# A change to a kernel

A Trainium2 kernel in raw Bass. Each change is traced through the code before it is run; then its result is given, and at the end why.

## The inputs

From the reference program:

~~~python
kernel_name = 'mk_decoder_preln_d2_seqx_r8_c05b1f'
~~~

The reference program's inputs, by name, type and shape:

~~~text
x: float32 [4, 256, 256]
ctx_512: float32 [4, 256, 64]
L0_attn_log_decay: float32 [16]
L0_attn_Wq: float32 [256, 256]
L0_attn_Wk: float32 [256, 256]
L0_attn_Wv: float32 [256, 256]
L0_attn_Wo: float32 [256, 256]
L0_attn_Wg1: float32 [256, 16]
L0_attn_Wg2: float32 [16, 256]
L0_attn_norm_w: float32 [256]
L0_xattn_W: float32 [1, 128]
L0_xattn_b: float32 [1]
L0_ffn_gate_w: float32 [16, 256]
L0_ffn_w1: float32 [16, 352, 256]
L0_ffn_w2: float32 [16, 256, 176]
L0_ffn_shared_w1: float32 [704, 256]
L0_ffn_shared_w2: float32 [256, 352]
L1_attn_wq: float32 [256, 256]
L1_attn_wk: float32 [256, 256]
L1_attn_wv: float32 [256, 256]
L1_attn_wo: float32 [256, 256]
L1_xattn_Wq: float32 [2048, 256]
L1_xattn_w_kc_q: float32 [16, 128, 192]
L1_xattn_w_kc_kv: float32 [16, 128, 64]
L1_xattn_W_qr: float32 [16, 192, 64]
L1_xattn_W_kr: float32 [16, 64, 64]
L1_xattn_Wo: float32 [256, 2048]
L1_ffn_gate_w: float32 [16, 256]
L1_ffn_w13: float32 [16, 352, 256]
L1_ffn_w2: float32 [16, 256, 176]
L1_ffn_sw13: float32 [704, 256]
L1_ffn_sw2: float32 [256, 352]
~~~

## The kernel

This version passes the check below. Parts that the changes do not touch are left out, as marked.

~~~python
from contextlib import ExitStack
import numpy as np
import concourse.bass as bass
from concourse import mybir
F32 = mybir.dt.float32
F32R = mybir.dt.float32r
BF16 = mybir.dt.bfloat16
ALU = mybir.AluOpType
ACT = mybir.ActivationFunctionType
AX = mybir.AxisListType.X
P = 128
D = 256
NB, SEQ = 4, 256
TILES = NB * SEQ // P
KD = D // P
HEADS, HD = 16, 16
EPS = 1e-5
NEG = -1e30
HALF = 512
# ... lines 20 to 28 left out
def pack_layout():
    at, n = {}, 0
    for name, width in (("wq", 4 * D), ("kcq", 4 * XQ), ("qrT", 2 * 4 * LO), ("krT", 4 * XC), ("kckv", 4 * XC), ("woT", 4 * D)):
        at[name] = (n, n + width)
# ... lines 33 to 35 left out
def cx_layout():
    at, n = {}, 0
    for name, width in (("cosq", 3 * 2 * SEQ), ("sinq", 3 * 2 * SEQ), ("coskv", SEQ), ("sinkv", SEQ)):
        at[name] = (n, n + width)
# ... lines 40 to 42 left out
def const_layout():
    at, n = {}, 0
# ... lines 45 to 47 left out
        at[name] = (n, n + width)
# ... lines 49 to 51 left out
def build(nc, d, out):
    with ExitStack() as ctx:
        def sb(name, shape, dt=F32, c=ctx):
            return c.enter_context(nc.sbuf_tensor(name, shape, dt))
        def sem(name):
            return ctx.enter_context(nc.semaphore(name))
        ps = ctx.enter_context(nc.psum_tensor("ps", [P, 8, 512], F32))
        X = sb("X", [P, TILES, D])
        xn = sb("xn", [P, TILES, D])
        cst = sb("cst", [P, CONST_W])
        stats = sb("stats", [P, TILES, 6])
        mv = sb("mv", [P, TILES, 2])
        sd = sb("sd", [P, TILES])
        rstd = sb("rstd", [P, TILES])
        epsc = sb("epsc", [P, 1])
        identb = sb("identb", [P, 128], BF16)
        negqs = sb("negqs", [P, 128], BF16)
        def k(name):
            a, b = CONST[name]
            return cst[:, a:b]
        ident = k("ident")
# ... lines 73 to 81 stand in the diff
        kT = sb("kT", [P, 2, SEQ])
        wqkv1 = sb("wqkv1", [P, 5, KD, D])
        phase = ExitStack()
        with phase:
# ... lines 86 to 112 stand in the diff
        with phase:
            xTh = sb("xTh", [P, KD, 2, HALF], F32R, c=phase)
            xTl = sb("xTl", [P, KD, 2, HALF], F32R, c=phase)
# ... lines 116 to 126 left out
            router_w = sb("router_w", [P, KD, E], c=phase)
# ... lines 128 to 138 left out
            zeros = sb("zeros", [P, HALF], F32R, c=phase)
            y_sb = sb("y_sb", [P, 2, 2, HALF], c=phase)
        phase = ExitStack()
# ... lines 142 to 169 left out
        w0_loaded, w1_loaded, xb_loaded = map(sem, ("w0_loaded", "w1_loaded", "xb_loaded"))
# ... lines 171 to 177 left out
        sig_done, g1_ready, gate_ready, q_ready, k_ready, v_ready = map(sem, ("sig_done", "g1_ready", "gate_ready", "q_ready", "k_ready", "v_ready"))
        spread_ready = sem("spread_ready")
# ... lines 180 to 182 left out
        pe_o, og_ready, sq_ready, pe_ss, rms_ready, rec_ready, on_ready, pe_out = map(
            sem, ("pe_o", "og_ready", "sq_ready", "pe_ss", "rms_ready", "rec_ready", "on_ready", "pe_out"))
# ... lines 185 to 193 left out
        pad_ready = sem("pad_ready")
# ... lines 195 to 206 left out
        HALVES = 2 * NB
        SLOTS = 6
        FIRST = (4, 4)
# ... lines 210 to 217 stand in the diff
            return 7 if l else 2 * (b % 2) + 1
        UNITS = NB * GROUPS
        def xscore_bank(ab):
# ... lines 221 to 230 left out
        def _(sp):
            xf = d["x"].rearrange("b n d -> (b n) d").rearrange("(t p) d -> p t d", p=P)
            for b in range(NB):
                sp.dma_start(X[:, 2 * b:2 * b + 2, :], xf[:, 2 * b:2 * b + 2, :]).then_inc(x_loaded[b], 16)
            sp.dma_start(xb_l[:, :, :], d["xb_l"]).then_inc(xb_loaded, 16)
            sp.dma_start(xb_r[:, :, :], d["xb_r"]).then_inc(xb_loaded, 16)
            sp.dma_start(xb_b[:, :], d["xb_b"]).then_inc(xb_loaded, 16)
            sp.dma_start(cst[:, :], d["const"]).then_inc(const_loaded, 16)
# ... lines 239 to 245 stand in the diff
                stage = 2 + 3 * l
                W = d[f"ffn{l}"]
                sp.wait_ge(x_done, 8 * stage)
                sp.dma_start(router_w[:, :, :], d[f"gate{l}"]).then_inc(router_w_in, 16)
                for c in range(RING):
                    sp.dma_start(raw[:, c, :], W[c, :, :]).then_inc(raw_in[l][c], 16)
                with sp.Fori(0, CHUNKS // RING - 1) as i:
                    for u in range(RING):
                        c = i * RING + u
                        sp.wait_ge(w_lo[l], c + 1)
                        sp.dma_start(raw[:, u, :], W[bass.ds(c + RING, 1), :, :].rearrange("a p n -> p (a n)")).then_inc(raw_in[l][u], 16)
                if l == 0:
                    sp.wait_ge(x_done, 8 * 3)
                    for hg in range(2):
                        sp.dma_start(wx[:, hg, :], d["wx"][hg, :, :]).then_inc(wx_in[hg], 16)
                    sp.wait_ge(x_done, 8 * 4)
                    sp.dma_start(kvc[:, :, :, :], d["kvc"]).then_inc(kvc_in, 16)
                    kv_tables = CX["coskv"][0]
                    sp.dma_start(cx[:, kv_tables:], d["cx"][:, kv_tables:]).then_inc(kvc_in, 16)
                    sp.dma_start(cx[:, 0:kv_tables], d["cx"][:, 0:kv_tables]).then_inc(cx_in, 16)
                    for hg in range(2, GROUPS):
                        sp.wait_ge(merged_o_copied, hg - 1)
                        sp.dma_start(wx[:, hg % 2, :], d["wx"][hg, :, :]).then_inc(wx_in[hg % 2], 16)
            of = out.rearrange("b n d -> (b n) d").rearrange("(t p) d -> p t d", p=P)
            for b in range(NB):
                sp.wait_ge(x_done, 8 * 5 + 2 * b + 2)
                sp.dma_start(of[:, 2 * b:2 * b + 2, :], X[:, 2 * b:2 * b + 2, :]).then_inc(out_done, 16)
            sp.wait_ge(out_done, 16 * NB)
        @block.vector
        def _(v):
# ... lines 276 to 292 left out
            def normalise(n, b):
# ... lines 294 to 297 left out
                for t in (2 * b, 2 * b + 1):
                    v.tensor_scalar(xn[:, t, :], X[:, t, :], mv[:, t, 0:1], rstd[:, t:t + 1],
                                    ALU.subtract, ALU.mult).then_inc(norm_done, 1)
            def flat(x):
                return x.rearrange("p m s -> p (m s)")
            def project0(b):
                v.wait_ge(sig_done, 3 * b + 1)
                v.tensor_tensor(flat(qT[:, b]), ps[:, 0, :], sg[:, 0, :], ALU.mult).then_inc(q_ready, 1)
                v.wait_ge(sig_done, 3 * b + 2)
                v.scalar_tensor_tensor(flat(kE[:, b]), ps[:, 1, :], k("even"), sg[:, 1, :], ALU.mult, ALU.mult).then_inc(k_ready, 1)
                v.scalar_tensor_tensor(flat(kO[:, b]), ps[:, 1, :], k("odd"), sg[:, 1, :], ALU.mult, ALU.mult).then_inc(k_ready, 1)
                v.wait_ge(sig_done, 3 * b + 3)
# ... lines 310 to 316 stand in the diff
                    v.wait_ge(pe_f, 4 * b + j + 1)
                    if b >= 1:
                        v.wait_ge(q_ready if j < 2 else k_sum, 4 + b if j < 2 else b)
                    v.tensor_tensor(sg[:, j, :].rearrange("p (m s) -> p m s", m=2), ps[:, j, :].rearrange("p (m s) -> p m s", m=2),
                                    k(tab).unsqueeze(1).to_broadcast([P, 2, SEQ]), ALU.mult).then_inc(rope_done, 1)
            def reciprocals(b):
# ... lines 323 to 344 stand in the diff
                    v.tensor_tensor(X[:, 2 * b + t, :], X[:, 2 * b + t, :], ps[:, out_bank(l, b), 256 * t:256 * t + 256], ALU.add).then_inc(
                        x_done if l else x_part, 1)
            def bilinear(b):
                if b == 0:
                    v.wait_ge(xsig_ready, NB)
                for t in (2 * b, 2 * b + 1):
                    v.scalar_tensor_tensor(X[:, t, :], xsig[:, t, :], 0.6, X[:, t, :], ALU.mult, ALU.add).then_inc(xb_part, 1)
                for t in (2 * b, 2 * b + 1):
                    v.wait_ge(xb_part, t + 1)
                    v.wait_ge(norm_done, 2 * norm_seq(1, b) + t % 2 + 1)
                    v.scalar_tensor_tensor(X[:, t, :], xn[:, t, :], 1.0 - 0.6, X[:, t, :], ALU.mult, ALU.add).then_inc(x_done, 2)
            def decayed(u, j):
# ... lines 357 to 359 left out
                if j < 4:
                    h = 8 * (j // 2) + 2 * (2 * (u % 2) + j % 2)
                    v.tensor_tensor(P0[:, u % 2, j, :, :], bank.rearrange("p (e q) -> p e q", e=2), DT[:, h:h + 2, :], ALU.mult).then_inc(p_done, 1)
                else:
                    h = 2 * (2 * (u % 2) + j - 4)
                    v.tensor_tensor(P1[:, u % 2, j - 4::2, :, :], bank.rearrange("p (m e q) -> p m e q", m=2, e=2),
                                    DT[:, :, 0:128].rearrange("p (m h) q -> p m h q", m=2)[:, :, h:h + 2, :], ALU.mult).then_inc(p_done, 1)
            def row_max(u, j):
                n = SLOTS * u + j
                v.wait_ge(pe_s, SLOTS * HALVES + n + 1)
# ... lines 370 to 374 left out
            def copy_transposed(u, g):
                n = 4 * u + g
                v.wait_ge(pe_ta, n + 1)
                v.tensor_copy(P0[:, u % 2, g, :, :].rearrange("p e q -> p (e q)"), ps[:, 2 + n % 2, :]).then_inc(ta_copied, 1)
            def attention0():
# ... lines 380 to 382 left out
                for u in range(HALVES + 2):
                    b = u // 2 - 1
                    for j in range(SLOTS):
                        if u < HALVES:
# ... lines 387 to 401 stand in the diff
                        if b >= 1 and (u % 2, j) == (0, 1):
                            normalise(1, b - 1)
                        if b >= 1 and (u % 2, j) == (0, 4):
# ... lines 405 to 412 left out
            def attention1():
                for b in range(NB):
                    project1(b)
                for u in range(HALVES + 3):
                    for j in range(SLOTS):
                        if u < HALVES:
                            row_max(u, j)
                        if j < 4 and 1 <= u <= HALVES:
                            copy_transposed(u - 1, j)
                        if u >= 2 and u % 2 == 0:
# ... lines 423 to 425 left out
                            if b < NB and j == 2:
                                spread_reciprocals(b)
                            if b >= 1 and j == 3:
# ... lines 429 to 436 stand in the diff
            def experts(l):
                for kk in range(KD):
                    for hf in range(2):
# ... lines 440 to 447 left out
                lg = ps[:, 7, 0:TILES * E].rearrange("p (t e) -> p t e", t=TILES)
# ... lines 449 to 451 left out
                v.tensor_tensor(logits_s[:, :, :], lg, nmx[:, :].unsqueeze(2).to_broadcast([P, TILES, E]), ALU.add).then_inc(logits_shifted, 1)
# ... lines 453 to 458 left out
                v.tensor_tensor(prob[:, :, 0:E], exp_logits[:, :, :], softmax_den[:, 1, :].unsqueeze(2).to_broadcast([P, TILES, E]), ALU.mult).then_inc(router_steps, 1)
# ... lines 460 to 470 left out
                if l == 1:
# ... lines 472 to 477 left out
                    v.tensor_tensor(comb[:, :, 0:E], comb[:, :, 0:E], softmax_den[:, 1, :].unsqueeze(2).to_broadcast([P, TILES, E]), ALU.mult).then_inc(router_steps, 1)
                for i, last in blocks(v):
                    for u in range(2 * RING):
# ... lines 481 to 485 left out
                        else:
# ... lines 487 to 489 left out
                            v.tensor_tensor(shared_gate[:, u % 2, :], silu_g[:, u % 2, :], row_shares[:, u % 2, :], ALU.mult).then_inc(gated[l], 1)
                            v.wait_ge(gated[l], n + 1 - SHARED_N)
                        v.wait_ge(pe_up_part[l], n + 1)
                        v.tensor_tensor(weighted_h[:, u % 2, :], ps[:, 5 + u % 2, :], gate[:, u % 2, :], ALU.mult).then_inc(weighted[l], 1)
# ... lines 494 to 512 left out
            def cross():
                v.wait_ge(x_done, 8 * 4)
                def rope(w, j):
# ... lines 516 to 519 left out
                    v.tensor_tensor(r1[:, j, :], ps[:, n % 2, :], kx("cosq")[:, 512 * j:512 * j + 512], ALU.mult).then_inc(rope_products, 1)
                    v.tensor_tensor(r2[:, j, :], ps[:, n % 2, :], kx("sinq")[:, 512 * j:512 * j + 512], ALU.mult).then_inc(rope_products, 1)
                gm = k("gmask").rearrange("p (j e) -> p j e", j=3)
                for hg in range(GROUPS):
                    if hg == 2:
                        v.wait_ge(kvc_in, 32)
                        for j, tab in enumerate(("coskv", "sinkv")):
                            v.tensor_tensor(kvc[:, j, :, :], kvc[:, j, :, :], kx(tab).unsqueeze(1).to_broadcast([P, NB, SEQ]), ALU.mult).then_inc(kv_products, 1)
# ... lines 528 to 534 left out
                    for part in range(2):
                        v.wait_ge(pe_merged_s, 2 * hg + part + 1)
                        for piece, j, e in ((0, 0, 0), (0, 0, 1), (1, 1, 0), (2, 1, 1), (3, 2, 0), (3, 2, 1)):
                            col = XC * ((j + e) % 2)
                            v.tensor_scalar(merged_s[:, hg, part, piece, col:col + XC], ps[:, 4 + part, 128 * j + XC * e:128 * j + XC * e + XC],
                                            gm[:, j, e:e + 1], None, ALU.mult).then_inc(merged_s_copied, 1)
                v.wait_ge(pe_kv_tokens, 1)
                v.tensor_copy(kv_tok[:, :, :], ps[:, 7, :].rearrange("p (t c) -> p t c", t=TILES)).then_inc(kv_tokens_copied, 1)
# ... lines 543 to 546 left out
                def row_max(w, st):
                    v.wait_ge(pe_xscores, 2 * w + st + 1)
# ... lines 549 to 551 left out
                def normalise_probs(w, st):
                    v.wait_ge(xprobs_done, 2 * w + st + 1)
                    v.reciprocal(rsum[:, st, :, :], sums[:, st, :, :]).then_inc(sums_inverted, 1)
                    v.wait_ge(sums_inverted, 2 * w + st + 1)
# ... lines 556 to 594 left out
            v.memset(epsc[:, :], EPS).then_inc(eps_ready, 1)
# ... lines 596 to 598 left out
            v.tensor_copy(identb[:, :], ident).then_inc(setup_v, 1)
# ... lines 600 to 606 left out
        def _(a):
            def norm(n, b):
# ... lines 609 to 611 left out
                a.activation(sd[:, 2 * b:2 * b + 2], mv[:, 2 * b:2 * b + 2, 1], ACT.Sqrt, bias=epsc[:, 0:1]).then_inc(norm_sd, 1)
            def decay(heads):
                for h in heads:
                    a.activation(DT[:, h, :], k("dist"), ACT.Exp, scale=ld_bc[:, h:h + 1]).then_inc(dt_exp, 1)
            def transposed_tokens(i, b):
                a.wait_ge(pe_xt, i + 1)
                a.activation(xT4[:, :, b, :], ps[:, 7, :].rearrange("p (k s) -> p k s", k=KD), ACT.Copy).then_inc(xt_ready, 1)
            def attention0():
                transposed_tokens(0, 0)
                for b in range(NB):
# ... lines 622 to 624 left out
                    a.activation(sg[:, 0, :], ps[:, 0, :], ACT.Sigmoid).then_inc(sig_done, 1)
# ... lines 626 to 628 left out
                    a.activation(sg[:, 1, :], ps[:, 1, :], ACT.Sigmoid).then_inc(sig_done, 1)
                    a.wait_ge(pe_v, b + 1)
                    a.activation(sg[:, 2, :], ps[:, 2, :], ACT.Sigmoid).then_inc(sig_done, 1)
                    a.wait_ge(pe_g1, b + 1)
                    a.activation(g1S[:, b, :], ps[0:HD, 3, 0:SEQ], ACT.Copy).then_inc(g1_ready, 1)
                    if b < 2:
# ... lines 635 to 656 stand in the diff
                    if b + 1 < NB:
                        transposed_tokens(NB + b + 1, b + 1)
                    if b == 0:
# ... lines 660 to 675 stand in the diff
                            g = 2 * (j // 2)
                            a.activation(P1[:, (u - 1) % 2, g:g + 2, :, :].rearrange("p g e q -> p (g e q)"), ps[:, 7, :], ACT.Copy).then_inc(tb_copied, 1)
                        if u >= 4 and (u % 2, j) == (0, 1):
                            norm(4, u // 2 - 2)
            def probabilities(u, j):
                n = SLOTS * u + j
# ... lines 682 to 694 stand in the diff
                a.wait_ge(raw_in[l][slot], 16 * (turn + 1))
                a.activation(whi[:, slot, :], raw[:, slot, :], ACT.Copy).then_inc(w_hi[l], 1)
            def experts(l):
                for kk in range(KD):
                    for hf in range(2):
                        n = 2 * kk + hf
                        a.wait_ge(pe_ffn_xt, 4 * l + n + 1)
                        a.activation(xTh[:, kk, hf, :], ps[:, n, :], ACT.Copy).then_inc(xt_hi, 1)
                a.wait_ge(router_w_in, 16 * (l + 1))
                a.activation(router_wh[:, :, :], router_w[:, :, :], ACT.Copy).then_inc(router_w_hi, 1)
                a.activation(expert_rows[:, :], k("expert_rows")[0:64, :], ACT.Copy).then_inc(expert_rows_ready, 1)
                for c in range(2):
                    split_hi(l, c, c, 0)
                for hf in range(2):
                    a.wait_ge(pe_logits, 2 * l + hf + 1)
                    a.activation(logits_t[:, hf, :], ps[0:E, 4 + hf, :], ACT.Copy).then_inc(logits_copied, 1)
                a.wait_ge(logits_shifted, l + 1)
                a.activation(exp_logits[:, :, :], logits_s[:, :, :], ACT.Exp).then_inc(logits_exp, 1)
                for i, last in blocks(a):
                    for u in range(2 * RING):
# ... lines 715 to 719 left out
                        a.activation(h_hi[:, u % 2, :], weighted_h[:, u % 2, :], ACT.Copy).then_inc(act_hi[l], 1)
                        if isinstance(n, int) and n < 2:
                            a.wait_ge(pe_combine_t, 2 * l + n + 1)
                            a.wait_ge(ffn_filled, 2 * (l + 1))
                            a.activation(shares[0:E, n, :], ps[0:E, 7, :], ACT.Copy).then_inc(combine_hi, 1)
                        if isinstance(n, int) and 2 <= n < 4:
                            a.wait_ge(pe_row_shares, 2 * l + n - 1)
                            a.activation(row_shares[:, n - 2, :], ps[:, 7, :], ACT.Copy).then_inc(row_shares_copied, 1)
                        if u % 2 == 0 and not (last and u // 2 + 2 >= RING):
                            split_hi(l, c + 2, (u // 2 + 2) % RING, i + (u // 2 + 2) // RING)
                for hf in range(2):
                    a.wait_ge(pe_down[l], 2 * CHUNKS + hf)
                    for mt in range(2):
                        a.activation(y_sb[:, mt, hf, :], ps[:, 2 * mt + hf, :], ACT.Copy).then_inc(y_copied, 1)
# ... lines 734 to 736 left out
            def cross():
                a.wait_ge(x_done, 8 * 4)
                for hg in range(GROUPS):
                    for jj in range(4):
                        a.wait_ge(pe_merged_q, 4 * hg + jj + 1)
                        a.activation(merged_q[:, hg, :, :, LO * jj:LO * jj + LO], ps[:, jj, 0:2 * XQ].rearrange("p (k h f) -> p k h f", k=KD, h=2),
                                     ACT.Copy).then_inc(merged_q_copied, 1)
                    a.wait_ge(pe_merged_o, hg + 1)
                    a.activation(merged_o[:, hg, :, :].rearrange("p e n -> p (e n)"), ps[:, 6, :], ACT.Copy).then_inc(merged_o_copied, 1)
                    a.wait_ge(pe_xt, 8 + hg + 1)
                    a.activation(xT4[:, :, hg, :], ps[:, 7, :].rearrange("p (k s) -> p k s", k=KD), ACT.Copy).then_inc(xt_ready, 1)
                a.wait_ge(kv_rotated, 1)
                a.activation(kvh[:, :, :], kvT[:, :, :], ACT.Copy).then_inc(kv_hi, 1)
                def exponentials(w, st):
                    if w >= 1:
                        a.wait_ge(sums_inverted, 2 * (w - 1) + st + 1)
                    for ab in range(2):
                        a.wait_ge(xmax_done, 4 * w + 2 * st + ab + 1)
                        for pair in range(2):
                            last = a.activation(probs_q[:, w % 2, st, ab, pair, :], ps[:, xscore_bank(ab), 256 * pair:256 * pair + 256], ACT.Exp,
                                                bias=neg_max[:, st, ab, pair:pair + 1], accum_out=sums[:, st, ab, pair:pair + 1])
                    last.then_inc(xprobs_done, 1)
                def copy_transposed(w, lt):
                    a.wait_ge(pe_probs_t, 4 * w + 2 * lt + 1)
                    a.activation(probs_t[:, 0, lt, :], ps[:, turned_bank(0), :], ACT.Copy).then_inc(probs_t_by_scalar, 1)
                def contexts(w):
                    a.wait_ge(pe_contexts, w + 1)
                    a.activation(contexts_sb[:, :, :].rearrange("p e s -> p (e s)"), ps[:, CONTEXT_BANK, :], ACT.Copy).then_inc(contexts_copied, 1)
                for w in range(UNITS):
                    a.wait_ge(pe_operand, w + 1)
                    a.activation(tSh[:, :, :].rearrange("p e s -> p (e s)"), ps[:, 2, :], ACT.Copy).then_inc(operand_hi, 1)
# ... lines 768 to 784 left out
            for b in range(NB):
                a.wait_ge(pe_xb, b + 1)
                a.activation(xsig[:, 2 * b:2 * b + 2, :].rearrange("p t s -> p (t s)"), ps[:, b, :], ACT.Sigmoid, bias=xb_b[:, 0:1]).then_inc(xsig_ready, 1)
# ... lines 788 to 791 left out
            attention1()
            cross()
            experts(1)
# ... lines 795 to 801 stand in the diff
                g.wait_ge(x_done, 8 * (2 + 3 * l))
                g.memset(shares[:, :, :].bitcast(F32), 0.0).then_inc(ffn_filled, 1)
# ... lines 804 to 810 stand in the diff
                g.wait_ge(rope_done, 4 * b + 4)
                if b >= 1:
                    g.wait_ge(k_ready, 2 * (NB + b))
                g.tensor_tensor(kT[:, :, :].rearrange("p m s -> p (m s)"), sg[:, 2, :], sg[:, 3, :], ALU.add).then_inc(k_sum, 1)
                g.wait_ge(k_sum, b + 1)
                g.tensor_scalar(kE[:, b], kT[:, :, :], k("even_s"), None, ALU.mult).then_inc(k_ready, 1)
                g.tensor_scalar(kO[:, b], kT[:, :, :], k("odd_s"), None, ALU.mult).then_inc(k_ready, 1)
# ... lines 818 to 830 left out
        def _(pe):
            def mm(o, l, r, start, stop):
                return pe.matmul(o, l, r, start=start, stop=stop, skip_group_check=True)
            def transposed_tokens(l, b):
# ... lines 835 to 838 left out
                for kk in range(KD):
                    for t in range(2):
                        last = pe.transpose(ps[:, 7, 256 * kk + 128 * t:256 * kk + 128 * t + 128], xn[:, 2 * b + t, 128 * kk:128 * kk + 128], ident)
                last.then_inc(pe_xt, 1)
            def features(l, bank, j, b):
                w = (wqkv0, wqkv1)[l]
                for m in range(2):
                    for kk in range(KD):
                        last = mm(ps[:, bank, 256 * m:256 * m + 256], w[:, j, kk, 128 * m:128 * m + 128], xT4[:, kk, b, :], kk == 0, kk == KD - 1)
                return last
            def tokens(l, bank, j, b):
                w = (wqkv0, wqkv1)[l]
                for st in range(2):
                    for kk in range(KD):
                        last = mm(ps[:, bank, 256 * st:256 * st + 256], xT4[:, kk, b, 128 * st:128 * st + 128], w[:, j, kk, :], kk == 0, kk == KD - 1)
                return last
            def gate(b):
# ... lines 856 to 863 stand in the diff
                for st in range(2):
                    for m in range(2):
# ... lines 866 to 881 stand in the diff
                if n >= TURN[0]:
                    pe.wait_ge(p_done, n - TURN[0] + 1)
                bank = ps[:, score_bank(0, n), :]
                g = 2 * (u % 2) + j % 2
                r = slice(32 * g, 32 * g + 32)
                for m in ((j // 2,) if j < 4 else (0, 1)):
                    for e, kk in enumerate((kE, kO)):
                        if j < 4:
                            last = mm(bank[:, 256 * e:256 * e + 256], kk[r, b, m, 0:128], qT[r, b, m, :], True, True)
                        else:
                            c = 256 * m + 128 * e
                            last = mm(bank[:, c:c + 128], kk[r, b, m, 128:256], qT[r, b, m, 128:256], True, True)
                last.then_inc(pe_s, 1)
            def scores_by_query(u, j):
                n, b = SLOTS * u + j, u // 2
                if n >= TURN[1]:
                    pe.wait_ge(p_done, SLOTS * HALVES + n - TURN[1] + 1)
# ... lines 899 to 913 left out
            def transpose_a(u, g):
                n, par = 4 * u + g, u % 2
                pe.wait_ge(p_done, SLOTS * (HALVES + u) + 3 + g)
# ... lines 917 to 931 left out
            def attention0():
# ... lines 933 to 939 left out
                pe.wait_ge(w0_loaded, 16 * 5)
# ... lines 941 to 960 left out
                for u in range(HALVES + 2):
                    for j in range(SLOTS):
                        if u < HALVES:
# ... lines 964 to 966 left out
                            if u == 0 and j == 1:
                                pe.wait_ge(gate_ready, NB)
                            scores_by_key(u, j)
                        if j == 1 and 1 <= u <= HALVES:
# ... lines 971 to 976 left out
                            if w == 6:
                                pe.wait_ge(x_part, 4)
                            pe.wait_ge(p_done, SLOTS * w + 6)
# ... lines 980 to 988 stand in the diff
                pe.wait_ge(w1_loaded, 16)
                transposed_tokens(1, 0)
                for b in range(NB):
# ... lines 992 to 1004 left out
                for u in range(HALVES + 2):
                    for j in range(SLOTS):
                        if u < HALVES:
# ... lines 1008 to 1015 left out
                        if j < 4 and 1 <= u <= HALVES:
                            if u == 1 and j == 0:
                                pe.wait_ge(rope_done, 4 * NB)
                            transpose_a(u - 1, j)
                            if j % 2:
# ... lines 1021 to 1034 stand in the diff
                        if j == 5 and 1 <= u <= HALVES:
                            w = u - 1
# ... lines 1037 to 1043 stand in the diff
                for kk in range(KD):
                    for hf in range(2):
                        for t in range(4):
                            pe.wait_ge(norm_done, 2 * norm_seq(stage, 2 * hf + t // 2) + t % 2 + 1)
                            last = pe.transpose(ps[:, 2 * kk + hf, 128 * t:128 * t + 128], xn[:, 4 * hf + t, 128 * kk:128 * kk + 128], ident)
# ... lines 1049 to 1051 left out
                for hf in range(2):
                    pairs = ((router_wh, xTh), (router_wl, xTh), (router_wh, xTl))
                    for j, (w, x) in enumerate(pairs):
                        for kk in range(KD):
                            last = mm(ps[0:E, 4 + hf, :], w[:, kk, :], x[:, kk, hf, :], j + kk == 0, j == 2 and kk == 1)
# ... lines 1057 to 1090 left out
                def shares_by_row(hf):
# ... lines 1092 to 1096 left out
                    mm(ps[:, 7, :], expert_rows[:, :], shares[:, hf, :], True, True).then_inc(pe_row_shares, 1)
# ... lines 1098 to 1119 left out
                for t in range(TILES):
                    if t % 4 == 0:
                        pe.wait_ge(y_copied, 4 * l + 2 * (t // 4) + 2)
                    for mt in range(2):
                        last = pe.transpose(ps[:, 7 - t // 2, 256 * (t % 2) + 128 * mt:256 * (t % 2) + 128 * mt + 128],
                                            y_sb[:, mt, t // 4, 128 * (t % 4):128 * (t % 4) + 128], ident)
                    if t % 2:
                        last.then_inc(pe_y_tokens, 1)
            def cross():
# ... lines 1129 to 1135 stand in the diff
                        pe.wait_ge(rope_products, 2 * (n - 2) + 2)
                    for part in range(2):
                        for kk in range(KD):
                            last = mm(ps[:, n % 2, 256 * part:256 * part + 256], merged_q[:, hg, kk, part, 128 * j:128 * j + 128], xT4[:, kk, b, :], kk == 0, kk == 1)
# ... lines 1140 to 1201 left out
                def scores(w, st):
# ... lines 1203 to 1207 left out
                    if 2 * w + st >= 1:
                        pe.wait_ge(xprobs_done, 2 * w + st)
# ... lines 1210 to 1280 left out
def constants():
    c = np.zeros((P, CONST_W), np.float32)
    p = np.arange(P)
    def put(name, a):
        lo, hi = CONST[name]
        c[:, lo:hi] = np.asarray(a, np.float32).reshape(P, hi - lo)
    put("ident", np.eye(P))
    q = np.arange(SEQ)
    put("dist", np.maximum(q[None] - p[:, None], 0))
    put("causal", q[None] >= p[:, None])
    put("neg_qs", np.where(p[None] > p[:, None], NEG, 0.0))
    head = (np.arange(3)[None] * P + p[:, None]) // LO
    put("gmask", head[:, :, None] == np.arange(3)[None, :, None] + np.arange(2)[None, None, :])
    put("even", (p // HD) % 2 == 0)
    put("odd", (p // HD) % 2 == 1)
# ... lines 1296 to 1303 stand in the diff
    put("cos", np.cos(ang))
    put("sin", np.where(dd[:, None] % 2 == 0, -1.0, 1.0) * np.sin(ang))
    r = p[:, None]
    put("expert_rows", (r < 64) & (r % 32 < E) & (p[None] // PER_EXPERT == r % 32))
    return c
def cross_constants():
    c = np.zeros((P, CX_W), np.float32)
    p = np.arange(P)
    pos = np.arange(SEQ, dtype=np.float32)
    def put(name, a):
        lo, hi = CX[name]
        c[:, lo:hi] = np.asarray(a, np.float32).reshape(P, hi - lo)
    def angles(dim, feature):
        inv = np.float32(1.0) / np.float32(10000.0) ** (np.arange(0, dim, 2, dtype=np.float32) / np.float32(dim))
# ... lines 1318 to 1326 left out
def cross_pack(i):
    o = np.zeros((GROUPS, P, XPACK), np.float32)
    def put(name, a):
        lo, hi = XP[name]
        o[:, 0:a.shape[1], lo:hi] = a.reshape(GROUPS, a.shape[1], hi - lo)
    def by_group(a, *axes):
        return a.reshape((GROUPS, 4) + a.shape[1:]).transpose(axes)
    put("wq", by_group(i["L1_xattn_Wq"].reshape(XH, XK, D), 0, 2, 1, 3))
    put("kcq", by_group(i["L1_xattn_w_kc_q"], 0, 2, 1, 3))
    put("qrT", by_group(i["L1_xattn_W_qr"].reshape(XH, 2, LO, XR), 0, 4, 2, 1, 3))
    put("krT", by_group(i["L1_xattn_W_kr"], 0, 3, 1, 2))
    put("kckv", by_group(i["L1_xattn_w_kc_kv"], 0, 2, 1, 3))
    put("woT", by_group(i["L1_xattn_Wo"].T.reshape(XH, XK, D), 0, 2, 1, 3))
# ... lines 1340 to 1353 stand in the diff
        o[:SHARED_CHUNKS].reshape(-1, D)[:SHARED] = shared
        o[SHARED_CHUNKS:] = experts.reshape(E, -1, PER_EXPERT, D).transpose(1, 0, 2, 3).reshape(-1, P, D)
        return o
    g = rows(w13[:, :INNER], s13[:SHARED]).reshape(CHUNKS, P, KD, P)
    u = rows(w13[:, INNER:], s13[SHARED:]).reshape(CHUNKS, P, KD, P)
    dn = rows(w2.transpose(0, 2, 1), s2.T)
    g = g.transpose(0, 3, 2, 1).reshape(CHUNKS, P, 2 * P)
    u = u.transpose(0, 3, 2, 1).reshape(CHUNKS, P, 2 * P)
    return np.concatenate([g, u, dn], axis=2)
def lay_out(i):
    i = {k: np.asarray(v) for k, v in i.items()}
    ctxT = i["ctx_512"].transpose(2, 0, 1)
    xw = i["L0_xattn_W"][0]
    half = (64, NB, SEQ)
    swap = np.arange(D) ^ 1
    turn = np.arange(XC) ^ (XC // 2)
    wq, wk, wv = (i[f"L1_attn_w{c}"] for c in "qkv")
    return {
        "x": i["x"],
        "const": constants(),
# ... lines 1374 to 1382 stand in the diff
        "wqkv1": np.stack([rows_to_lhs(w.T) for w in (wq, wq[swap], wk, wk[swap], wv)], axis=1),
        "gate0": rows_to_lhs(i["L0_ffn_gate_w"].T),
        "gate1": rows_to_lhs(i["L1_ffn_gate_w"].T),
        "wx": cross_pack(i),
        "cx": cross_constants(),
        "kvc": np.stack([np.concatenate([ctxT, ctxT]), np.concatenate([ctxT[turn], ctxT[turn]])], axis=1),
# ... lines 1389 to 1406 left out
~~~

## The check

Each version is built for the chip and then run in the instruction-level simulator with its race detector on. The run must end, and the outputs must be finite and agree with the reference within bounds. A version can fail by a data race, a semaphore race, a deadlock, NaN or inf, wrong values, a read of memory that it has not written, or a refusal by the build. The simulator fills memory that was never written with NaN and refuses most reads of bytes that still belong to an earlier tile.

## Change 1, to the kernel above

~~~diff
--- before.py
+++ after.py
@@ -73,9 +73,9 @@
         a_ctx = ctx.enter_context(ExitStack())
         wqkv0 = sb("wqkv0", [P, 3, KD, D])
         wg1 = sb("wg1", [P, KD, HD])
-        wg2 = sb("wg2", [HD, 4, 128])
-        wo_gap = sb("wo_gap", [P, 2, 4, D])
-        normw = sb("normw", [P, 4])
+        wg2 = sb("wg2", [HD, KD, 128])
+        wo = sb("wo", [P, 2, KD, D])
+        normw = sb("normw", [P, KD])
         ld_bc = sb("ld_bc", [P, HEADS])
         xT4 = sb("xT4", [P, KD, NB, SEQ])
         xb_b = sb("xb_b", [P, 1])
@@ -86,27 +86,27 @@
             qT = sb("qT", [P, NB, 2, SEQ], c=phase)
             kE = sb("kE", [P, NB, 2, SEQ], c=phase)
             kO = sb("kO", [P, NB, 2, SEQ], c=phase)
-            vpad = sb("vpad", [P, TILES, HEADS, 32], c=phase)
+            vpad = sb("vpad", [P, TILES, 32 * HEADS], c=phase)
             P0 = sb("P0", [P, 2, 4, 2, 256], c=phase)
             P1 = sb("P1", [P, 2, 4, 2, 128], c=phase)
             sg = sb("sg", [P, 4, 512], c=phase)
-            og = sb("og", [P, 2, 512], c=phase)
-            on = sb("on", [P, 4, SEQ], c=phase)
+            og = sb("og", [P, 2, SEQ], c=phase)
+            on = sb("on", [P, 2, SEQ], c=phase)
             with ExitStack() as layer0:
                 DT = sb("DT", [P, HEADS, SEQ], c=layer0)
                 g1S = sb("g1S", [HD, NB, SEQ], c=layer0)
-                sgate = sb("sgate", [P, NB, 2, 512], c=layer0)
-                sq = sb("sq", [P, 2, 512], c=layer0)
-                rms = sb("rms", [P, 2, 512], c=layer0)
+                sgate = sb("sgate", [P, NB, 512], c=layer0)
+                sq = sb("sq", [P, 512], c=layer0)
+                rms = sb("rms", [P, 512], c=layer0)
                 xb_l = sb("xb_l", [P, NB, SEQ], c=layer0)
                 xb_r = sb("xb_r", [P, NB, SEQ], c=layer0)
                 xsig = sb("xsig", [P, TILES, SEQ], c=layer0)
-                rrec = sb("rrec", [P, 2, 512], c=layer0)
+                rrec = sb("rrec", [P, 2, SEQ], c=layer0)
             with ExitStack() as layer1:
                 nm = sb("nm", [P, 2, 2, 4, 2], c=layer1)
                 psum_q = sb("psum_q", [P, 2, 32], c=layer1)
                 prec_q = sb("prec_q", [P, 32], c=layer1)
-                prec_r = sb("prec_r", [P, 32, 32], c=layer1)
+                prec_r = sb("prec_r", [P, 32, HD], c=layer1)
                 Q0 = sb("Q0", [P, 2, 4, 2, 128], c=layer1)
                 Q1 = sb("Q1", [P, 2, 4, 2, 256], c=layer1)
         phase = ExitStack()
@@ -210,8 +210,14 @@
         TURN = (4, 3)
         def score_bank(l, n):
             return FIRST[l] + n % TURN[l]
-        def value_bank(l, b, m):
-            return m if l else 2 * (b % 2) + m
+        def value_bank(l, b):
+            return 0 if l else 2 * (b % 2)
+        RECIPROCAL_BANK = 1
+        def value_columns(t):
+            return vpad[:, t, :].rearrange("p (h c) -> p h c", h=HEADS)[:, :, 0:HD]
+        def value_weights(t, m, g, e):
+            at = 64 * (4 * m + g) + HD * e
+            return vpad[:, t, at:at + 32]
         def norm_seq(n, b):
             return (b, NB + 2 * b, NB + 2 * b + 1)[n] if n < 3 else NB * n + b
         def out_bank(l, b):
@@ -239,7 +245,7 @@
             sp.dma_start(wqkv0[:, :, :, :], d["wqkv0"]).then_inc(w0_loaded, 16)
             sp.dma_start(wg1[:, :, :], d["wg1"]).then_inc(w0_loaded, 16)
             sp.dma_start(wg2[:, :, :], d["wg2"]).then_inc(w0_loaded, 16)
-            sp.dma_start(wo_gap[:, :, :, :], d["wo_gap"]).then_inc(w0_loaded, 16)
+            sp.dma_start(wo[:, :, :, :], d["wo"]).then_inc(w0_loaded, 16)
             sp.dma_start(normw[:, :], d["normw"]).then_inc(w0_loaded, 16)
             sp.dma_start(wqkv1[:, :, :, :], d["wqkv1"]).then_inc(w1_loaded, 16)
             for l in range(2):
@@ -310,7 +316,7 @@
                 if b == 0:
                     v.wait_ge(pad_ready, 1)
                 for st in range(2):
-                    v.tensor_tensor(vpad[:, 2 * b + st, :, 0:HD], ps[:, 2, 256 * st:256 * st + 256].rearrange("p (h e) -> p h e", h=HEADS),
+                    v.tensor_tensor(value_columns(2 * b + st), ps[:, 2, 256 * st:256 * st + 256].rearrange("p (h e) -> p h e", h=HEADS),
                                     sg[:, 2, 256 * st:256 * st + 256].rearrange("p (h e) -> p h e", h=HEADS), ALU.mult).then_inc(v_ready, 1)
             def project1(b):
                 for j, tab in enumerate(("cos", "sin", "cos", "sin")):
@@ -323,22 +329,21 @@
                 v.wait_ge(p_done, SLOTS * (HALVES + 2 * b + 2))
                 v.reciprocal(prec_q[:, :], psum_q[:, b % 2, :]).then_inc(rec_ready, 1)
             def spread_reciprocals(b):
-                v.wait_ge(rec_ready, 2 * NB + b + 1)
+                v.wait_ge(rec_ready, NB + b + 1)
                 if b >= 1:
-                    v.wait_ge(pe_ss, HALVES + 2 * b)
-                v.tensor_copy(prec_r[:, :, :], prec_q[:, :].unsqueeze(2).to_broadcast([P, 32, 32])).then_inc(spread_ready, 1)
-            def scaled(l, b, m):
+                    v.wait_ge(pe_ss, NB + b)
+                v.tensor_copy(prec_r[:, :, :], prec_q[:, :].unsqueeze(2).to_broadcast([P, 32, HD])).then_inc(spread_ready, 1)
+            def scaled(l, b):
                 if b >= 1:
                     v.wait_ge(pe_out, NB * l + b)
                 if l == 0:
-                    v.wait_ge(rec_ready, 2 * b + m + 1)
-                    for e in range(2):
-                        c = slice(256 * e, 256 * e + 256)
-                        v.scalar_tensor_tensor(on[:, 2 * m + e, :], og[:, m, c], normw[:, 2 * m + e:2 * m + e + 1], rrec[:, m, c],
-                                               ALU.mult, ALU.mult).then_inc(on_ready, 1)
+                    v.wait_ge(rec_ready, b + 1)
+                    for m in range(2):
+                        v.scalar_tensor_tensor(on[:, m, :], og[:, m, :], normw[:, m:m + 1], rrec[:, m, :], ALU.mult, ALU.mult).then_inc(on_ready, 1)
                 else:
-                    v.wait_ge(pe_ss, HALVES + 2 * b + m + 1)
-                    v.tensor_tensor(on[:, 2 * m:2 * m + 2, :].rearrange("p e q -> p (e q)"), og[:, m, :], ps[:, m, :], ALU.mult).then_inc(on_ready, 2)
+                    v.wait_ge(pe_ss, NB + b + 1)
+                    v.wait_ge(og_ready, NB + b + 1)
+                    v.tensor_tensor(flat(on[:, :, :]), flat(og[:, :, :]), ps[:, RECIPROCAL_BANK, :], ALU.mult).then_inc(on_ready, 2)
             def add_out(l, b):
                 v.wait_ge(pe_out, NB * l + b + 1)
                 for t in range(2):
@@ -387,15 +392,12 @@
                             decayed(u, j)
                         if b < 0:
                             continue
-                        if u % 2 == 0 and j in (2, 3):
-                            m = j - 2
+                        if (u % 2, j) == (0, 2):
                             v.wait_ge(pe_o, 2 * b + 2)
                             v.wait_ge(gate_ready, NB)
-                            v.tensor_tensor(og[:, m, :], ps[:, value_bank(0, b, m), :], sgate[:, b, m, :], ALU.mult).then_inc(og_ready, 1)
+                            v.tensor_tensor(flat(og[:, :, :]), ps[:, value_bank(0, b), :], sgate[:, b, :], ALU.mult).then_inc(og_ready, 1)
                         if (u % 2, j) == (1, 0):
-                            scaled(0, b, 0)
-                        if (u % 2, j) == (1, 2):
-                            scaled(0, b, 1)
+                            scaled(0, b)
                         if (u % 2, j) == (1, 5):
                             add_out(0, b)
                             norm_statistics(1, b)
@@ -429,8 +431,8 @@
                                 normalise(4, b - 1)
                         if u >= 3 and u % 2 and u // 2 - 1 < NB:
                             b = u // 2 - 1
-                            if j in (2, 3):
-                                scaled(1, b, j - 2)
+                            if j == 2:
+                                scaled(1, b)
                             if j == 5:
                                 add_out(1, b)
                                 norm_statistics(4, b)
@@ -635,22 +637,19 @@
                         decay(range(8 * b, 8 * b + 8))
                 gate(NB - 1)
                 for b in range(NB):
-                    for m in range(2):
-                        a.wait_ge(og_ready, 2 * b + m + 1)
-                        a.activation(sq[:, m, :], og[:, m, :], ACT.Square).then_inc(sq_ready, 1)
-                    for m in range(2):
-                        a.wait_ge(pe_ss, 2 * b + m + 1)
-                        a.activation(rms[:, m, :], ps[:, value_bank(0, b, m), :], ACT.Ln, bias=epsc[:, 0:1], scale=1.0 / HD).then_inc(rms_ready, 1)
-                    for m in range(2):
-                        a.wait_ge(rms_ready, 2 * b + m + 1)
-                        a.activation(rrec[:, m, :], rms[:, m, :], ACT.Exp, scale=-0.5).then_inc(rec_ready, 1)
+                    a.wait_ge(og_ready, b + 1)
+                    a.activation(sq[:, :], og[:, :, :].rearrange("p m s -> p (m s)"), ACT.Square).then_inc(sq_ready, 1)
+                    a.wait_ge(pe_ss, b + 1)
+                    a.activation(rms[:, :], ps[:, value_bank(0, b), :], ACT.Ln, bias=epsc[:, 0:1], scale=1.0 / HD).then_inc(rms_ready, 1)
+                    a.wait_ge(rms_ready, b + 1)
+                    a.activation(rrec[:, :, :].rearrange("p m s -> p (m s)"), rms[:, :], ACT.Exp, scale=-0.5).then_inc(rec_ready, 1)
                     if b >= 1:
                         norm(2, b - 1)
                     norm(1, b)
                 norm(2, NB - 1)
             def gate(b):
                 a.wait_ge(pe_gate, b + 1)
-                a.activation(sgate[:, b, :, :], ps[:, 5:7, :], ACT.Sigmoid).then_inc(gate_ready, 1)
+                a.activation(sgate[:, b, :], ps[:, 5, :], ACT.Sigmoid).then_inc(gate_ready, 1)
             def attention1():
                 transposed_tokens(NB, 0)
                 for b in range(NB):
@@ -660,16 +659,15 @@
                         a.wait_ge(pad_ready, 2)
                     a.wait_ge(pe_v, NB + b + 1)
                     for st in range(2):
-                        a.activation(vpad[:, 2 * b + st, :, 0:HD], ps[:, 6, 256 * st:256 * st + 256].rearrange("p (h e) -> p h e", h=HEADS),
+                        a.activation(value_columns(2 * b + st), ps[:, 6, 256 * st:256 * st + 256].rearrange("p (h e) -> p h e", h=HEADS),
                                      ACT.Copy).then_inc(v_ready, 1)
                 for u in range(HALVES + 3):
                     for j in range(SLOTS):
                         if u < HALVES:
                             probabilities(u, j)
                         if j == 0 and 3 <= u <= HALVES + 1 and u % 2:
-                            for m in range(2):
-                                a.wait_ge(pe_o, HALVES + u - 1)
-                                a.activation(og[:, m, :], ps[:, value_bank(1, 0, m), :], ACT.Copy).then_inc(og_ready, 1)
+                            a.wait_ge(pe_o, HALVES + u - 1)
+                            a.activation(og[:, :, :].rearrange("p m s -> p (m s)"), ps[:, value_bank(1, 0), :], ACT.Copy).then_inc(og_ready, 1)
                         if j in (1, 3) and 1 <= u <= HALVES:
                             n = 2 * (u - 1) + j // 2
                             a.wait_ge(pe_tb, n + 1)
@@ -682,13 +680,13 @@
                 bank = ps[:, score_bank(1, n), :]
                 a.wait_ge(max_done, n + 1)
                 if j == 0 and u >= 4 and u % 2 == 0:
-                    a.wait_ge(rec_ready, 2 * NB + u // 2 - 1)
+                    a.wait_ge(rec_ready, NB + u // 2 - 1)
                 if j < 2:
                     heads = [(Q0[:, u % 2, 2 * m + j, e, :], bank[:, 256 * m + 128 * e:256 * m + 128 * e + 128], 0, m, e) for m in range(2) for e in range(2)]
                 else:
                     heads = [(Q1[:, u % 2, j - 2, e, :], bank[:, 256 * e:256 * e + 256], 1, j // 2 - 1, e) for e in range(2)]
                 for dst, src, qt, m, e in heads:
-                    at = 16 * qt + 8 * m + 4 * e + 2 * (u % 2) + j % 2
+                    at = 16 * qt + 8 * m + 2 * (2 * (u % 2) + j % 2) + e
                     last = a.activation(dst, src, ACT.Exp, bias=nm[:, u % 2, qt, 2 * m + j % 2, e:e + 1], accum_out=psum_q[:, u // 2 % 2, at:at + 1])
                 last.then_inc(p_done, 1)
             def split_hi(l, c, slot, turn):
@@ -795,7 +793,7 @@
         @block.gpsimd
         def _(g):
             g.dma_start(ld_bc[:, :], d["ld"]).then_inc(ld_loaded, 16)
-            g.memset(vpad[:, :, :, :], 0.0).then_inc(pad_ready, 1)
+            g.memset(vpad[:, :, :], 0.0).then_inc(pad_ready, 1)
             g.wait_ge(dt_exp, HEADS)
             g.tensor_tensor(DT[:, :, :], DT[:, :, :], k("causal").unsqueeze(1).to_broadcast([P, HEADS, SEQ]), ALU.mult).then_inc(dt_ready, 1)
             def zero_fill(l):
@@ -804,7 +802,7 @@
                 g.memset(zeros[:, :].bitcast(F32), 0.0).then_inc(ffn_filled, 1)
             zero_fill(0)
             g.wait_ge(x_done, 8 * 3)
-            g.memset(vpad[:, :, :, :], 0.0).then_inc(pad_ready, 1)
+            g.memset(vpad[:, :, :], 0.0).then_inc(pad_ready, 1)
             for b in range(NB):
                 g.wait_ge(rope_done, 4 * b + 2)
                 g.tensor_tensor(qT[:, b].rearrange("p m s -> p (m s)"), sg[:, 0, :], sg[:, 1, :], ALU.add).then_inc(q_ready, 1)
@@ -856,8 +854,8 @@
                 pe.wait_ge(g1_ready, b + 1)
                 if b >= 1:
                     pe.wait_ge(gate_ready, b)
-                for grp in range(4):
-                    last = mm(ps[:, 5 + grp // 2, 256 * (grp % 2):256 * (grp % 2) + 256], wg2[:, grp, :], g1S[:, b, :], True, True)
+                for m in range(2):
+                    last = mm(ps[:, 5, 256 * m:256 * m + 256], wg2[:, m, :], g1S[:, b, :], True, True)
                 last.then_inc(pe_gate, 1)
             def mixed_values(l, u):
                 b = u // 2
@@ -866,16 +864,14 @@
                         for e in range(2):
                             for gi in range(2):
                                 g = 2 * (u % 2) + gi
-                                last = mm(ps[32 * g:32 * g + 32, value_bank(l, b, m), 256 * e + 128 * st:256 * e + 256], vpad[:, 2 * b + st, 8 * m + 2 * g + e, :],
-                                          (P0 if st == 0 else P1)[:, u % 2, 2 * m + gi, e, :], st == 0 and e == 0, st == 1)
+                                last = mm(ps[32 * g:32 * g + 32, value_bank(l, b), 256 * m + 128 * st:256 * m + 256], value_weights(2 * b + st, m, g, e),
+                                          (P0 if st == 0 else P1)[:, u % 2, 2 * m + gi, e, :], st + m + e == 0, st + e == 2)
                 last.then_inc(pe_o, 1)
             def output(l, b):
-                for grp in range(4):
-                    if grp % 2 == 0:
-                        pe.wait_ge(on_ready, 4 * (NB * l + b) + grp + 2)
+                for m in range(2):
+                    pe.wait_ge(on_ready, 2 * (NB * l + b) + m + 1)
                     for t in range(2):
-                        last = mm(ps[:, out_bank(l, b), 256 * t:256 * t + 256], on[:, grp, 128 * t:128 * t + 128], wo_gap[:, l, grp, :],
-                                  grp == 0 and t == 0, grp == 3)
+                        last = mm(ps[:, out_bank(l, b), 256 * t:256 * t + 256], on[:, m, 128 * t:128 * t + 128], wo[:, l, m, :], m + t == 0, m == 1)
                 last.then_inc(pe_out, 1)
             def scores_by_key(u, j):
                 n, b = SLOTS * u + j, u // 2
@@ -980,9 +976,8 @@
                             mixed_values(0, w)
                         b = u // 2 - 1
                         if b >= 0 and (u % 2, j) == (0, 4):
-                            for m in range(2):
-                                pe.wait_ge(sq_ready, 2 * b + m + 1)
-                                mm(ps[:, value_bank(0, b, m), :], k("block_ones"), sq[:, m, :], True, True).then_inc(pe_ss, 1)
+                            pe.wait_ge(sq_ready, b + 1)
+                            mm(ps[:, value_bank(0, b), :], k("block_ones"), sq[:, :], True, True).then_inc(pe_ss, 1)
                         if b >= 0 and (u % 2, j) == (1, 4):
                             output(0, b)
             def attention1():
@@ -1021,14 +1016,13 @@
                                 transpose_b(u - 1, j // 2)
                         b = (u - 3) // 2
                         if 3 <= u <= HALVES + 1 and u % 2 and j == 1:
+                            pe.wait_ge(spread_ready, b + 1)
                             for m in range(2):
-                                pe.wait_ge(og_ready, HALVES + 2 * b + m + 1)
-                                pe.wait_ge(spread_ready, b + 1)
-                                for e in range(2):
-                                    for qt in range(2):
-                                        at = 16 * qt + 8 * m + 4 * e
-                                        last = pe.transpose(ps[:, m, 256 * e + 128 * qt:256 * e + 128 * qt + 128], prec_r[:, at:at + 4, :].rearrange("p g c -> p (g c)"), ident)
-                                last.then_inc(pe_ss, 1)
+                                for qt in range(2):
+                                    at = 16 * qt + 8 * m
+                                    last = pe.transpose(ps[:, RECIPROCAL_BANK, 256 * m + 128 * qt:256 * m + 128 * qt + 128],
+                                                        prec_r[:, at:at + 8, :].rearrange("p h c -> p (h c)"), ident)
+                            last.then_inc(pe_ss, 1)
                         if 3 <= u <= HALVES + 1 and u % 2 and j == 4:
                             pe.wait_ge(tb_copied, min(2 * u, 2 * HALVES))
                             output(1, b)
@@ -1037,7 +1031,7 @@
                             pe.wait_ge(ta_copied, 4 * w + 4)
                             pe.wait_ge(tb_copied, 2 * w + 2)
                             if w >= 2 and w % 2 == 0:
-                                pe.wait_ge(on_ready, 4 * (NB + w // 2))
+                                pe.wait_ge(on_ready, 2 * (NB + w // 2))
                             mixed_values(1, w)
             def experts(l):
                 stage = 2 + 3 * l
@@ -1129,7 +1123,7 @@
                 def part_of(slot, name, rows=P):
                     a, b = XP[name]
                     return wx[0:rows, slot, a:b]
-                pe.wait_ge(on_ready, 8 * NB)
+                pe.wait_ge(on_ready, 4 * NB)
                 def latent_queries(w, j):
                     b, hg, n = w // GROUPS, w % GROUPS, 3 * w + j
                     if n >= 2:
@@ -1296,8 +1290,7 @@
     scale = 1.0 / HD ** 0.5
     put("even_s", ((p // HD) % 2 == 0) * scale)
     put("odd_s", ((p // HD) % 2 == 1) * scale)
-    same = (p[:, None] // 32) == (p[None] // 32)
-    put("block_ones", same & (p[:, None] % 32 < HD))
+    put("block_ones", (p[:, None] // HD) == (p[None] // HD))
     dd = p % HD
     inv = np.float32(10000.0) ** (-(np.arange(0, HD, 2, dtype=np.float32) / np.float32(HD)))
     ang = (q.astype(np.float32)[None] * inv[dd // 2][:, None]).astype(np.float32)
@@ -1340,14 +1333,6 @@
     return o
 def rows_to_lhs(w):
     return w.reshape(KD, P, -1).transpose(1, 0, 2)
-def gap_rows(w):
-    n = w.shape[1]
-    o = np.zeros((4, 32, 4, n), w.dtype)
-    w = w.reshape(2, 4, 2, HD, n)
-    for m in range(2):
-        for e in range(2):
-            o[:, 0:HD, 2 * m + e] = w[m, :, e]
-    return o.reshape(P, 4, n)
 def expert_pack(w13, w2, s13, s2):
     def rows(experts, shared):
         o = np.zeros((CHUNKS, P, D), np.float32)
@@ -1374,9 +1359,9 @@
         "ld": np.broadcast_to(i["L0_attn_log_decay"], (P, HEADS)),
         "wqkv0": np.stack([rows_to_lhs(i[f"L0_attn_W{c}"]) for c in "qkv"], axis=1),
         "wg1": rows_to_lhs(i["L0_attn_Wg1"]),
-        "wg2": gap_rows(i["L0_attn_Wg2"].T).transpose(2, 1, 0),
-        "wo_gap": np.stack([gap_rows(i["L0_attn_Wo"]), gap_rows(i["L1_attn_wo"].T)], axis=1),
-        "normw": gap_rows(i["L0_attn_norm_w"].reshape(D, 1))[:, :, 0],
+        "wg2": i["L0_attn_Wg2"].reshape(HD, KD, P),
+        "wo": np.stack([rows_to_lhs(i["L0_attn_Wo"]), rows_to_lhs(i["L1_attn_wo"].T)], axis=1),
+        "normw": i["L0_attn_norm_w"].reshape(KD, P).T,
         "xb_l": np.concatenate([ctxT, np.broadcast_to(xw[64:, None, None], half)]),
         "xb_r": np.concatenate([np.broadcast_to(xw[:64, None, None], half), ctxT]),
         "xb_b": np.broadcast_to(i["L0_xattn_b"].reshape(1, 1), (P, 1)),
~~~

### Trace

1. The diff, hunk by hunk.
   - `wg2`, `wo`, `normw` shrink from 4 gapped groups to KD=2.
   - `vpad` becomes flat, [P, TILES, 512]; `og`, `on`, `sgate`, `sq`, `rms`, `rrec`, `prec_r` shrink.
   - `value_bank` becomes 0/2 (layer 0) or 0 (layer 1). `RECIPROCAL_BANK` = 1; `value_columns` and `value_weights` are new.
   - The DMA of `wo` is renamed; `project0` writes through `value_columns`.
   - `spread_reciprocals`, `scaled`: new counts on `rec_ready`, `pe_ss`, `og_ready`, `on_ready`.
   - The vector loops make one `og` product and one `scaled` per b.
   - Scalar: one Square, Ln and Exp per b; gate reads bank 5 only; one `og` copy in layer 1; `at` of `psum_q` is reordered.
   - Gpsimd memsets are reshaped.
   - PE: gate, `mixed_values`, `output`, sums of squares, reciprocal transposes and the `on_ready` waits.
   - Host: `block_ones` in 16-blocks; `gap_rows` removed.

2. Do the overlapping weight slices give the right heads? `at = 64 * (4 * m + g) + HD * e`, width 32. Head h holds columns 32h..32h+15, with zeros up to 32h+31.
   - m=0, g=0, e=0: columns 0..31, so head 0 lands in rows 0–15 and zeros in 16–31.
   - e=1: columns 16..47, so zeros in rows 0–15 and head 1 in rows 16–31.
   - Last, m=1, g=3, e=1: 464..495, inside 512, which is zeros of head 14 then head 15.
   
   Row 32g+16e+c of block m is feature 128m+32g+16e+c = 16(8m+2g+e)+c, the natural order. The zeros come from `g.memset(vpad[:, :, :], 0.0)`. `pad_ready` 1 and 2 are awaited before the value writes, which touch only 0:HD of each 32.

3. Do the start flags survive both m sharing one bank? The order is st, m, e, gi. For u=0: (0,0,0) with gi=0 and 1 has start, in quadrants 0 and 1. The Trainium skill's PSUM page says `first_mm` clears the bits of the whole bank on the written quadrants, and a later matmul without it overwrites where clear and adds where set. So m=0,e=1 adds; m=1,e=0 (columns 256..511) overwrites; m=1,e=1 adds; st=1 adds on 128..255 and 384..511. Unit u=1 starts in quadrants 2 and 3, disjoint from unit 0. All 512 columns on 128 rows are written. `output` has start only at m+t=0; t=1 overwrites cleared bits and m=1 adds. Numbers are sound.

4. Do the host arrays match? `wo` is `rows_to_lhs`, [P, KD, D], stacked on axis 1 to [P, 2, KD, D]: row p of block m is feature 128m+p, as step 2 needs. `wg2` reshapes [16, 256] to [16, 2, 128]; `normw` is `reshape(KD, P).T`. `block_ones` sums 16 consecutive rows, one head, and Ln keeps `scale=1.0 / HD`. Five DMAs still feed `w0_loaded` = 80.

5. Layer 0 counts. Each of `og_ready`, `sq_ready`, `pe_ss`, `rms_ready`, `rec_ready` rises by 1 per b, and `on_ready` by 2.
   - b=0: `og_ready` 1 → Square, `sq_ready` 1 → PE, `pe_ss` 1 → Ln, `rms_ready` 1 → Exp, `rec_ready` 1 → `scaled`, `on_ready` 2, and `output` waits for 1 then 2.
   - b=3: 4 throughout, `on_ready` 8.
   
   Does a cycle form? Vector issues `og` at (0,2), PE's square sum stands at (0,4), and `scaled` at (1,0). PE's scores up to j=4 need `p_done` 6u+1, given by `decayed(u, 0)` before `og`. No cycle.

6. Single-buffered tiles in layer 0: can Square of b+1 overwrite `sq` under PE? Scalar waited `pe_ss` b+1 earlier in its queue. Can Exp of b+1 overwrite `rrec` while `scaled(0, b)` reads it? `og_ready` b+2 shows a later instruction of the vector queue completing, and with it `scaled(0, b)` before it. Another chain exists too: add_out's `pe_out` wait precedes the next `og` product on vector, and `pe_out` follows PE's `on_ready` waits, hence completion of `scaled(0, b)`. The same chain orders `og` and `rms`.

7. Layer 0 banks. Values use 0 or 2, output 1 or 3. PE's square sum overwrites the value bank only after `sq_ready`, which follows vector's read of it. Reuse at w=6 waits `x_part` 4, so b=0 and 1 are added out, and Ln of b=1 precedes that. The wait for w=4 is left out. Output to bank 3 at b=1 follows scalar's `g1` reads, since PE's `gate` waited `g1_ready`. Gate uses bank 5 alone, and PE waits `gate_ready` NB before the score at j=1, bank 5.

8. Layer 1 counts, starting from `og_ready`=4, `pe_ss`=4, `rec_ready`=4, `on_ready`=8.
   - b=0: `spread_reciprocals` waits `rec_ready` 5; transposes give `pe_ss` 5; `scaled` waits `pe_ss` 5 and `og_ready` 5; `on_ready` becomes 10; `output` waits 9 and 10.
   - b=2: 7, 7, 7, `on_ready` 14.
   - b=3: 8, 8, 8, `on_ready` 16, equal to cross's `4 * NB`.
   - `probabilities` at u=4 waits `rec_ready` 5, the first reciprocal.
   - `spread_reciprocals(1)` waits `pe_ss` 5, so the transposes have read `prec_r`.

9. PE's `og_ready` wait before the transposes is removed. Does anything now overwrite an unread bank? The transposes go to bank 1, while `og` is copied from bank 0. Bank 1's first use at u=3 follows PE's `rope_done` 4·NB wait at u=1. Its second, at u=5, must follow vector's read of b=0: PE's `output(1, 0)` at u=3, j=4 waited `on_ready` 10, raised by that read. Bank 0 restarts at w=2 (u=3, j=5) behind `on_ready` 2·(NB+1)=10, and `scaled` itself waited `og_ready` 5. For b=3, w=6 waits 14. Scalar rewriting `og` at u=5 waits `pe_o` 12, which follows w=2 on PE, so vector's read is done.

10. Is the reciprocal order consistent? `at` = 16qt+8m+2(2(u%2)+j%2)+e = 16qt+8m+2g+e. `prec_r[:, at:at+8, :]` flattens to 8·16=128 columns, row 16(2g+e)+c, the row of step 2; the destination 256m+128qt matches the query halves. The other index users, `P0`/`P1` slot 2m+gi, have gi=j%2. The layer 1 product has one PSUM input.

11. Could vector hang on its new `og_ready` wait at u=3, j=2? Scalar makes that copy at u=3, j=0, after `probabilities(3, 0)`, which needs `row_max(3, 0)`, issued earlier on vector, and `pe_o` 10 from PE at u=2. PE reaches the transposes at u=3, j=1 once `spread_ready` 1 comes from the earlier vector position.

12. SBUF use falls. The riskiest new access is the reciprocal transpose into bank 1 without the `og_ready` wait; it is closed by the split of banks and by `pe.wait_ge(on_ready, 2 * (NB * l + b) + m + 1)`. No fault remains on the printed lines, and the forecast is a pass, with residual doubt on counts in lines left out.

Verdict before the run: it passes the check (chance of passing: 92 in 100).

### Result

The version passed the check. It also gave the right result on a Trainium2 chip.

## Why change 1 passed

A near version failed with a data race:

~~~text
RaceCondition: Single-core race (core 0)
READ(og) without proper synchronization with prior op WRITE(og) which is Activation instruction #283, but this READ is only synchronized with Activation instructions through #278.
Prior Instruction I-2819 : ACT Activation wait:S[pe_o]>=10 out=[dt.float32@og_set:[[512, 128], [1, 512]]] in=[dt.float32@ps_set:[[4096, 128], [1, 512]], 0, 1, 0] func=ActivationFunctionType.Copy  update:S[og_ready]++1
Current Instruction I-1087 : DVE TensorTensor out=[dt.float32@on_set:[[512, 128], [1, 512]]] in=[dt.float32@og_set:[[512, 128], [1, 512]], dt.float32@ps_set+512:[[4096, 128], [1, 512]]] op=AluOpType.mult  update:S[on_ready]+=2
~~~

From that version to this one:

~~~diff
--- before.py
+++ after.py
@@ -343,4 +343,5 @@
                 else:
                     v.wait_ge(pe_ss, NB + b + 1)
+                    v.wait_ge(og_ready, NB + b + 1)
                     v.tensor_tensor(flat(on[:, :, :]), flat(og[:, :, :]), ps[:, RECIPROCAL_BANK, :], ALU.mult).then_inc(on_ready, 2)
             def add_out(l, b):
@@ -1360,5 +1361,5 @@
         "wg1": rows_to_lhs(i["L0_attn_Wg1"]),
         "wg2": i["L0_attn_Wg2"].reshape(HD, KD, P),
-        "wo": np.stack([rows_to_lhs(i["L0_attn_Wo"]), rows_to_lhs(i["L1_attn_wo"])], axis=1),
+        "wo": np.stack([rows_to_lhs(i["L0_attn_Wo"]), rows_to_lhs(i["L1_attn_wo"].T)], axis=1),
         "normw": i["L0_attn_norm_w"].reshape(KD, P).T,
         "xb_l": np.concatenate([ctxT, np.broadcast_to(xw[64:, None, None], half)]),
~~~

The change most easily breaks at the layer 1 product of `og` and the spread reciprocals. The old PE block waited on `og_ready` before its transposes, so vector's wait on `pe_ss` also covered scalar's copy into `og`. The new block waits only for `spread_ready`, and its transposes go to `RECIPROCAL_BANK`, so `pe_ss` no longer says anything about `og`.

The passing version keeps order with `v.wait_ge(og_ready, NB + b + 1)` in `scaled`. The copy at u=3 raises `og_ready` to 5, and vector waits for 5 at b=0.

The near version lacks that line. Its message names a WRITE(og) by the ACT Activation that waits `S[pe_o]>=10` and updates `og_ready`, against a DVE TensorTensor that reads `og_set` and `ps_set+512` and adds 2 to `on_ready`. `pe_o` 10 is the copy at u=3, and offset 512 is bank 1, so the pair is the b=0 copy and the b=0 product. The rule comes from the message: the read was ordered with scalar only through instruction #278, and the write is #283.

The near version also lacks `.T` on `L1_attn_wo`. The message does not concern it; its effect on values is not run alone.

The trace in hindsight. The forecast was right. Steps 8 and 9 decided it: `scaled` waits `pe_ss` 5 and `og_ready` 5, and step 9 notes that the PE wait on `og_ready` went away and that `scaled` carries its own. Step 12 names the transpose into bank 1 as the riskiest access; the near version's run puts the race on vector's read of `og`, which step 9 mentions only in passing. Step 4 checked the layout of `wo` without tracing the `.T`. Step 7 rested partly on left-out lines (the wait for w=4), as it said; the pass settles that doubt for the simulator, and the reported chip run gave the right result.

To carry over. When a wait on one engine is dropped because its instruction no longer touches the buffer's bank, check every later access that had been ordered through that engine's semaphore, and find its own wait on the writer or something else that orders it, such as another chain of waits.
